# A change to a kernel

A Trainium2 kernel in raw Bass for eight cores. Each change is traced through the code before it is run; then its result is given, and at the end why.

## The inputs

The reference program's inputs, by name, type and shape, before any split over the cores:

~~~text
L0_attn_x: float32 [4, 4096, 2048]
L0_attn_Wq: float32 [2048, 2048]
L0_attn_bq: float32 [2048]
L0_attn_Wk: float32 [2048, 2048]
L0_attn_bk: float32 [2048]
L0_attn_Wv: float32 [2048, 2048]
L0_attn_bv: float32 [2048]
L0_attn_Wo: float32 [2048, 2048]
L0_attn_bo: float32 [2048]
L0_ffn_ln_w: float32 [2048]
L0_ffn_ln_b: float32 [2048]
L0_ffn_W1: float32 [8192, 2048]
L0_ffn_b1: float32 [8192]
L0_ffn_W2: float32 [2048, 8192]
L0_ffn_b2: float32 [2048]
~~~

## The kernel

This version passes the check below. Parts that the changes do not touch are left out, as marked.

~~~python
import math
import numpy as np
import concourse.bass as bass
import concourse.mybir as mybir
F32 = mybir.dt.float32
BF16 = mybir.dt.bfloat16
I32 = mybir.dt.int32
I16 = mybir.dt.int16
I8 = mybir.dt.int8
AF = mybir.ActivationFunctionType
ALU = mybir.AluOpType
AX = mybir.AxisListType
B, S, E, H, D = 4, 4096, 2048, 16, 128
F1 = 8192
T = 2048
KT = E // 128
INVSQ = 1.0 / math.sqrt(D)
EPS = 1e-5
QCLAMP = 2.0 ** -40
EXPMASK = 0x7F800000
INVBASE = 254 << 23
EXPMASK16 = 0x7F80
INVBASE16 = 254 << 7
MAGIC = 12582912.0
RSQ_SEED = 0x5F3759DF
SQ_SEED = 0x1FBD1DF5
GUARD = 1.06
UNITS = ([("V", 0, 0), ("V", 1, 0), ("K", 0, 0), ("Q", 0, 0), ("V", 2, 0), ("K", 1, 0), ("Q", 1, 0),
          ("K", 2, 0), ("Q", 2, 0), ("K", 3, 0), ("Q", 3, 0), ("V", 3, 0)]
         + [("V", 0, 1), ("K", 0, 1), ("K", 1, 1), ("V", 1, 1), ("K", 2, 1), ("K", 3, 1), ("V", 2, 1), ("V", 3, 1)])
PERIODS = [(u, b) for b in range(4) for u in (0, 1)]
for _u in range(2, len(UNITS)):
    PERIODS += [(_u, b) for b in (range(4) if UNITS[_u][2] == 0 else range(4, 8))]
NP_ = len(PERIODS)
NE = 4 * NP_
USLOT = [0, 1, 2] + [k % 2 for k in range(len(UNITS) - 3)]
UUSE = [sum(1 for w in range(u) if USLOT[w] == USLOT[u]) for u in range(len(UNITS))]
ULAST = [max(p for p in range(NP_) if PERIODS[p][0] == u) for u in range(len(UNITS))]
NQ = 128
def period_of(kind, g, b):
    u = UNITS.index((kind, g, 0 if b < 4 else 1))
    return PERIODS.index((u, b))
def pe_order():
    first = [[p for p, (u, b) in enumerate(PERIODS) if u == w] for w in range(len(UNITS))]
    slots = []
    slots += [(first[1][0], s) for s in range(4)]
    for b in (1, 2):
        slots += [(first[u][b], s) for u in (0, 1) for s in (1, 3)]
    slots += [(p, s) for p in first[4] for s in (1, 3)]
    slots += [(first[11][0], 3)] + [(p, s) for p in first[11][1:] + first[12][:1] for s in (1, 3)][:7]
    tiles = {x: 4 + k for k, x in enumerate(slots)}
    due = None
    for p, (u, b) in enumerate(PERIODS):
        for s in range(4):
            if p == 0:
                yield ("T", s)
            yield ("E", 4 * p + s)
            if s == 1 and due is not None:
                yield ("N", due)
                due = None
            if (p, s) in tiles:
                yield ("T", tiles[p, s])
        if UNITS[u][0] != "V":
            due = p
ORDER = list(pe_order())
QAFTER = {}
def _spread():
    slack, done = 0.0, 0
    first = 4 * ULAST[2] + 3
    for n, (what, i) in enumerate(ORDER):
        if what == "E":
            slack += 3.5 - (0.0 if UNITS[PERIODS[i // 4][0]][0] == "V" else 2.4)
            if i < first:
                slack = 0.0
        elif what == "T":
            slack -= 5.0
        elif what == "N":
            slack -= 0.7
        if slack >= 9.3:
            QAFTER[n] = 1
            done += 1
            slack -= 9.3
    return done
QA = _spread()
NC_, ND_ = 16, (8, 5, 3)
NB_ = NQ - QA - NC_ - sum(ND_)
QB = QA + NB_
assert QB % 2 == 0 and QB >= 64
VW = 130
XSLOT = [i % 4 if i < 16 else i % 2 for i in range(32)]
XUSE = [sum(1 for w in range(i) if XSLOT[w] == XSLOT[i]) for i in range(32)]
XPREV = [max([w for w in range(i) if XSLOT[w] == XSLOT[i]], default=None) for i in range(32)]
XLOADS = {j: [i for i in range(32) if XPREV[i] is not None and XPREV[i] - 1 == j] for j in range(-1, 32)}
LASTQ = max(u for u in range(12) if UNITS[u][0] != "V")
def b_chunk(gq):
    return (gq + 1) * NB_ // 64 > gq * NB_ // 64
F1_ORDER = [("F1", 0, 0), ("F1", 0, 1), ("F1", 1, 0), ("F2", 0), ("F1", 1, 1), ("F1", 2, 0), ("F2", 1),
            ("F1", 2, 1), ("F1", 3, 0), ("F2", 2), ("F1", 3, 1), ("F2", 3)]
HALVES = [x[1:] for x in F1_ORDER if x[0] == "F1"]
F2_PARTS = [[(16 * t + e, a) for e in range(16) for a in range(2)] for t in range(3)]
F2_PARTS.append([(48 + 8 * g + e, a) for g in range(2) for a in range(2) for e in range(8)])
F2_SEQ = [x for part in F2_PARTS for x in part]
GSLOT = {(0, 0): 0, (0, 1): 1, (1, 0): 2, (1, 1): 0, (2, 0): 1, (2, 1): 2, (3, 0): 0, (3, 1): 1}
def build():
    nc = bass.Bass("TRN2", target_bir_lowering=False)
    sems = {}
    def sem(name):
        if name not in sems:
            sems[name] = nc.alloc_semaphore(name)
        return sems[name]
    def din(name, shape, dtype=F32):
        return nc.dram_tensor(name, shape, dtype, kind="ExternalInput").ap()
# ... lines 113 to 131 left out
    outT = nc.dram_tensor("outT", [KT, 128, T], F32, kind="ExternalOutput").ap()
    def dtmp(name, shape, dtype):
        return nc.dram_tensor(name, shape, dtype, kind="Internal").ap()
# ... lines 135 to 145 left out
    def const(name, shape, dtype):
        size = int(np.prod(shape[1:])) * (2 if dtype in (BF16, I16) else 4)
        t = nc.alloc_sbuf_tensor_at(name, shape, dtype, offset=top[0])
        top[0] += (size + 31) // 32 * 32
        return t
# ... lines 151 to 155 left out
    bo_s = const("bo_s", [128, KT], F32)
    b1_s = const("b1_s", [128, 64], F32)
    b2_s = const("b2_s", [128, KT], F32)
    boe = const("boe", [128, KT], F32)
# ... lines 160 to 172 left out
    KB = 1024
    def at(name, shape, dtype, kb):
        return nc.alloc_sbuf_tensor_at(name, shape, dtype, offset=R0 + int(kb * KB))
# ... lines 176 to 191 left out
    wos = [at("wo_a", [128, KT, 512], BF16, 64), at("wo_b", [128, KT, 512], BF16, 188)]
# ... lines 193 to 204 left out
    acs = at("acs", [128, 8, 512], F32, 80)
# ... lines 206 to 212 left out
    acl = at("acl", [128, 2, 512], F32, 190)
    h2 = at("h2", [128, 2, 512], BF16, 194)
    fo = at("fo", [128, 512], BF16, 196)
    ob = at("ob", [128, 3, 512], F32, 198)
    psum = nc.alloc_psum_tensor("psum", [128, 8, 512], F32)
    def bk(i):
        return psum[:, i, :]
    def av_part(s):
        return psum[:, 4 + 2 * s:6 + 2 * s, 0:2 * VW].rearrange("p b (j c) -> p b j c", c=VW)
    def at_part(s):
        return psum[:, 4 + 2 * s:6 + 2 * s, 384:512].bitcast(BF16)
    def ln_slot(i):
        return i if i < 16 else 16 + i % 2
    def tp_half(n):
        return psum[:, 5 + n % 2, :].bitcast(BF16)
    def v_evict_count(e):
        a = sum(1 for x in range(e + 1) if UNITS[PERIODS[x // 4][0]][0] == "V")
        return a, e + 1 - a
    EV = [v_evict_count(e) for e in range(NE)]
    def is_v(e):
        return UNITS[PERIODS[e // 4][0]][0] == "V"
    def wait_evicted(eng, e):
        if is_v(e):
            eng.wait_ge(sem("s_vev"), EV[e][0])
        else:
            eng.wait_ge(sem("v_rope"), EV[e][1])
    def wait_stored(eng, p):
        eng.wait_ge(sem(f"st_done{p % 2}"), 16 * (p // 2 + 1))
    NORMS = [i for what, i in ORDER if what == "N"]
    NCOL = {}
# ... lines 243 to 248 left out
    def bcast_mid(a2d, n, m):
        return bass.AP(a2d.tensor, a2d.offset, [a2d.ap[0], [0, n], [1, m]])
    def bcast_in(a2d, n, m):
        return bass.AP(a2d.tensor, a2d.offset, [a2d.ap[0], [1, n], [0, m]])
    def chunk_src(c):
        src = w1h if c < 64 else w2h
        c = c % 64
        return src[c // 2, :, (c % 2) * 2048:(c % 2 + 1) * 2048]
    NQK = sum(1 for e in range(NE) if not is_v(e))
    with nc.Block() as blk:
        @blk.gpsimd
        def _(g):
            g.memset(ones[:], 1.0).then_inc(sem("g_ones"), 1)
            g.dma_start(ident[:], eye).then_inc(sem("c_id"), 16)
            def load_unit(u):
                kind, grp, _ = UNITS[u]
                src = {"V": wv_u, "K": wk_u, "Q": wq_u}[kind]
                s = USLOT[u]
                for k4 in range(4):
                    g.dma_start(wsl[s][:, 4 * k4:4 * k4 + 4, :],
                                src[grp, :, k4 * 2048:(k4 + 1) * 2048]).then_inc(sem(f"w_ld{s}"), 16)
            load_unit(0)
            for dst, src, name in ((bq_s, bqT, "c_bq"), (bk_s, bkT, "c_bk"), (bv_s, bvT, "c_bv"),
                                   (bo_s, boT, "c_bo"), (b1_s, b1T, "c_b1"), (b2_s, b2T, "c_b2")):
                g.dma_start(dst[:], src).then_inc(sem(name), 16)
            g.wait_ge(sem("s_xn"), 1)
            load_unit(1)
            g.wait_ge(sem("s_xn"), 8)
            load_unit(2)
            g.dma_start(cosb[:], cosT[:, 0:T]).then_inc(sem("c_cos"), 16)
            g.dma_start(ssb[:], ssT[:, 0:T]).then_inc(sem("c_ss"), 16)
            def rope_sum(e, nr):
                p = e // 4
                g.wait_ge(sem("v_rope"), nr + 1)
                if e % 4 == 0 and p >= 2:
                    wait_stored(g, p - 2)
                g.tensor_tensor(stage[:, p % 2, e % 4, 0:512], t1[:, nr % 2, :], t2[:, nr % 2, :],
                                ALU.add).then_inc(sem("v_st"), 1)
            after = {}
            for u in range(3, len(UNITS)):
                prev = max(w for w in range(u) if USLOT[w] == USLOT[u])
                after.setdefault(4 * ULAST[prev] + 3, []).append(u)
            nr = 0
            for e in range(NE):
# ... lines 293 to 301 left out
                if e == 4 * ULAST[18] - 1:
# ... lines 303 to 308 left out
                    g.dma_start(nall[:].rearrange("p a b -> p (a b)"), nsrc).then_inc(sem("nm_ld"), 16)
            def load_wo(wu):
                for k4 in range(4):
                    g.dma_start(wos[wu % 2][:, 4 * k4:4 * k4 + 4, :],
                                wo_u[wu, :, k4 * 2048:(k4 + 1) * 2048]).then_inc(sem(f"wo_ld{wu % 2}"), 16)
            g.wait_ge(sem("t_e"), NE)
            load_wo(0)
            g.wait_ge(sem("v_prep"), 16)
            load_wo(1)
            def load_q(c):
                if c >= NQ:
                    return
                g.dma_start(qin[:, c % 2, :], chunk_src(c)).then_inc(sem(f"q_ldp{c % 2}"), 16)
            def after_q(c):
                g.wait_ge(sem("v_q"), c + 1)
                if c % 2 == 1:
                    et, gg = divmod(c // 2 - 32, 2)
                    g.dma_start(w2q[et, :, gg * 4096:(gg + 1) * 4096],
                                qout2[:].rearrange("p a b -> p (a b)")).then_inc(sem("q_st2"), 16)
                load_q(c + 2)
            for c in range(QB, NQ):
                if c == QB + 4:
                    g.wait_ge(sem("t_c"), 16)
                    load_wo(2)
                if c == QB + 8:
                    g.wait_ge(sem("t_c"), 32)
                    load_wo(3)
                after_q(c)
            g.wait_ge(sem("s_c"), 64)
            for r in range(64 + 1):
                if r < 64:
                    tb, et = r // 16, r % 16
                    tok = slice(tb * 512, (tb + 1) * 512)
                    if r == 0:
                        for p in range(8):
                            g.wait_ge(sem(f"ac_st{p}"), 16 * 8)
                        g.wait_ge(sem("xnt_st"), 16 * 4)
                    if r >= 2:
                        g.wait_ge(sem("v_out"), r - 1)
                    g.dma_start(xft[:, r % 2, :], xnT_h[et, :, tok]).then_inc(sem(f"xf_ld{r % 2}"), 16)
                    g.dma_start(acl[:, r % 2, :], acc_h[et, :, tok]).then_inc(sem(f"ac_ld{r % 2}"), 16)
                    if r >= 3:
                        g.wait_ge(sem(f"o_st{r % 3}"), 16 * (r // 3))
                    g.dma_start(ob[:, r % 3, :], xT[et, :, tok]).then_inc(sem(f"xo_ld{r % 3}"), 16)
                if r >= 1:
                    q = r - 1
                    g.wait_ge(sem("v_out"), q + 1)
                    g.dma_start(outT[q % 16, :, (q // 16) * 512:(q // 16 + 1) * 512],
                                ob[:, q % 3, :]).then_inc(sem(f"o_st{q % 3}"), 16)
            for p in range(3):
                g.wait_ge(sem(f"o_st{p}"), 16 * len(range(p, 64, 3)))
        @blk.sync
        def _(sy):
            def load_x(i):
                if XPREV[i] is not None:
                    sy.wait_ge(sem("s_xn"), XPREV[i] + 1)
                sy.dma_start(xb[XSLOT[i]][:], xs[i * 128:(i + 1) * 128, :]).then_inc(sem(f"x_ld{XSLOT[i]}"), 16)
            def load_q(c):
                if c >= QB + 2:
                    return
                if c < 2:
                    sy.wait_ge(sem("t_e"), 4 * ULAST[2] + 4)
                sy.dma_start(qin[:, c % 2, :], chunk_src(c)).then_inc(sem(f"q_ld{c % 2}"), 16)
            def after_q(c):
                sy.wait_ge(sem("v_q"), c + 1)
                if c % 2 == 1:
                    if c < 64:
                        pair = c // 2
                        for s in range(2):
                            dst = w1q[2 * pair + s].rearrange("(a b) x -> b a x", a=2)
                            src = qout[64 * s:64 * s + 64].rearrange("b (a x) o -> b a (x o)", a=2)
                            sy.dma_start(dst, src).then_inc(sem("q_st"), 16)
                    else:
                        et, gg = divmod(c // 2 - 32, 2)
                        sy.dma_start(w2q[et, :, gg * 4096:(gg + 1) * 4096],
                                     qout[:].rearrange("p a b -> p (a b)")).then_inc(sem("q_st"), 32)
                load_q(c + 2)
            def load_head(h):
                s = h % 2
                if h >= 2:
                    sy.wait_ge(sem("t_s"), 64 * (h - 1))
                grp = h // 4
                need = ([period_of("K", grp, b) for b in range(8)] + [period_of("Q", grp, b) for b in range(4)]
                        + [period_of("V", grp, b) for b in range(8)])
                for par in range(2):
                    wait_stored(sy, max(p for p in need if p % 2 == par))
                sy.dma_start(kts[s][:], k_t[h]).then_inc(sem(f"k_ld{s}"), 16)
                sy.dma_start(qts[s][:], q_t[h]).then_inc(sem(f"qh_ld{s}"), 16)
                if h >= 2:
                    sy.wait_ge(sem("t_p"), 64 * (h - 1))
                sy.dma_start(vhs[s][:].rearrange("p a b -> p (a b)"), v_h[h]).then_inc(sem(f"v_ld{s}"), 16)
            def load_head0():
                sy.wait_ge(sem("s_tp"), 64)
                load_head(0)
            for i in [0, 1, 2, 3] + XLOADS[-1]:
                load_x(i)
            c = 0
            for n, (what, i) in enumerate(ORDER):
                if what == "T":
                    for w in XLOADS[i]:
                        load_x(w)
                if what == "E" and i == 4 * ULAST[2] + 3:
                    load_q(0)
                    load_q(1)
                for _ in range(QAFTER.get(n, 0)):
                    after_q(c)
                    c += 1
                for b in range(4):
                    if what == "E" and i == 4 * ULAST[5 + b] + 3:
                        sy.wait_ge(sem("s_tp"), 8 * (b + 1))
                        sy.dma_start(xnT_h[:, :, b * 512:(b + 1) * 512].rearrange("a p t -> p a t"),
# ... lines 420 to 429 left out
            def load_p(m):
                if m >= 1:
                    sy.wait_ge(sem("v_hb"), m)
                sy.dma_start(hf32[:], xs[m * 128:(m + 1) * 128, :]).then_inc(sem("p_ld"), 16)
# ... lines 434 to 448 left out
            assert c == QB
            def load_xlt(tb, kt):
                if kt == 0 and tb >= 2:
                    sy.wait_ge(sem("t_f"), 64 * (tb - 1))
                sy.dma_start(xlt[tb % 2][:, kt, :],
                             xlq_h[tb * 512:(tb + 1) * 512, kt * 128:(kt + 1) * 128],
                             transpose=True).then_inc(sem(f"xl_ld{tb % 2}"), 16)
            def load_w1(f):
                t_, a = HALVES[f // 32]
                ot = a * 32 + f % 32
                if f >= 4:
                    sy.wait_ge(sem("t_f"), f - 3)
                sy.dma_start(w1t[:, f % 4].rearrange("p a b -> p (a b)"),
                             w1q[ot]).then_inc(sem(f"w1_ld{f % 4}"), 16)
            def load_w2(m):
                r, a = F2_SEQ[m]
                et = r % 16
                if m >= 4:
                    sy.wait_ge(sem("t_w2"), m - 3)
                sy.dma_start(w2t[:, m % 4].rearrange("p a b -> p (a b)"),
                             w2q[et, :, a * 4096:(a + 1) * 4096]).then_inc(sem(f"w2_ld{m % 4}"), 16)
            sy.wait_ge(sem("t_p"), 1024)
            sy.wait_ge(sem("v_av"), 64)
            sy.wait_ge(sem("xlq_st"), 16 * 16)
            for kt in range(KT):
                load_xlt(0, kt)
            sy.wait_ge(sem("q_st"), 32 * (QB // 2))
            for f in range(4):
                load_w1(f)
            f = m = 0
            for step in F1_ORDER:
# ... lines 480 to 486 left out
                else:
                    if step[1] == 0:
                        sy.wait_ge(sem("q_st2"), 16 * ((NQ - QB) // 2))
                    for k in range(32):
                        load_w2(m)
# ... lines 492 to 495 left out
        def _(t):
# ... lines 497 to 499 left out
            for what, i in ORDER:
                if what == "T":
                    t.wait_ge(sem("s_xn"), i + 1)
                    for hf in range(2):
                        if ntp >= 2:
                            t.wait_ge(sem("s_tp"), ntp - 1)
                        dst = tp_half(ntp)
                        for k in range(8):
                            col = (hf * 8 + k) * 128
                            mm = t.transpose(dst[:, k * 128:(k + 1) * 128], xnb[:, i % 2, col:col + 128], ident[:])
                        mm.then_inc(sem("t_tp"), 1)
                        ntp += 1
                elif what == "N":
                    k = NORMS.index(i)
                    t.wait_ge(sem("s_sq"), 4 * (k + 1))
                    if k >= 1:
                        t.wait_ge(sem("v_nm"), k)
                    for j in range(4):
                        mm = t.matmul(psum[32 * j:32 * j + 32, 7, :], ones[:, 0:32], sq[:, j, :], start=True, stop=True)
                    mm.then_inc(sem("t_n"), 1)
                else:
                    e = i
                    u, b = PERIODS[e // 4]
                    kind, grp, _ = UNITS[u]
                    s4 = e % 4
                    t.wait_ge(sem(f"w_ld{USLOT[u]}"), 64 * (UUSE[u] + 1))
                    t.wait_ge(sem("s_tp"), 2 * (4 * b + (s4 + 1 if kind == "V" else 4)))
                    if e >= 5:
                        wait_evicted(t, e - 5)
                    w = wsl[USLOT[u]]
                    for kt in range(KT):
                        if kind == "V":
                            mm = t.matmul(bk(e % 5), xnt[:, b % 6, kt, s4 * 128:(s4 + 1) * 128], w[:, kt, :],
                                          start=(kt == 0), stop=(kt == KT - 1))
                        else:
                            mm = t.matmul(bk(e % 5), w[:, kt, s4 * 128:(s4 + 1) * 128], xnt[:, b % 6, kt, :],
                                          start=(kt == 0), stop=(kt == KT - 1))
                    mm.then_inc(sem("t_e"), 1)
            for e in range(NE - 5, NE):
                wait_evicted(t, e)
            def back(gq):
                t.wait_ge(sem("v_an"), gq + 1)
                for j in range(4):
                    mm = t.transpose(at_part(gq % 2)[:, j // 2, (j % 2) * 128:(j % 2 + 1) * 128],
                                     an[:, gq % 2, j, :], ident[:])
                mm.then_inc(sem("t_at"), 1)
            for gp in range(1024 + 2):
                if gp < 1024:
# ... lines 548 to 553 left out
                    for k in range(2):
                        kc = 2 * i + k
                        mm = t.matmul(bk(2 * (gp % 2) + k), kts[h % 2][:, kc * 128:(kc + 1) * 128],
                                      qts[h % 2][:, qb * 512:(qb + 1) * 512], start=True, stop=True)
                    mm.then_inc(sem("t_s"), 1)
                if gp >= 2:
                    gv = gp - 2
                    gq, h, i = gv // 16, gv // 64, gv % 16
                    if gv % 64 == 0:
                        t.wait_ge(sem(f"v_ld{h % 2}"), 16 * (h // 2 + 1))
                    if i == 0 and gq >= 2:
                        t.wait_ge(sem("v_av"), gq - 1)
                    t.wait_ge(sem("s_p"), gv + 1)
                    out = av_part(gq % 2)
                    for k in range(2):
                        kc = 2 * i + k
                        for j in range(4):
                            mm = t.matmul(out[:, j // 2, j % 2, 0:D + 1],
                                          pt[:, gv % 6, k * 512 + j * 128:k * 512 + (j + 1) * 128],
                                          vhs[h % 2][:, kc, 0:D + 1],
                                          start=(kc == 0 and j % 2 == 0), stop=(kc == 31 and j % 2 == 1))
                    mm.then_inc(sem("t_p"), 1)
                    if i == 11 and gq >= 1:
                        back(gq - 1)
            def bias_part(wu):
                if wu == 0:
                    t.wait_ge(sem("c_bv"), 16)
                if wu < 2:
                    t.wait_ge(sem("v_av"), 64)
                else:
                    t.wait_ge(sem("v_boe"), wu - 1)
                for e4 in range(4):
                    for kt in range(KT):
                        mm = t.matmul(psum[:, 6 + wu % 2, e4:e4 + 1], wos[wu % 2][:, kt, e4 * 128:(e4 + 1) * 128],
                                      bv_s[:, kt:kt + 1], start=(kt == 0), stop=(kt == KT - 1))
                mm.then_inc(sem("t_bv"), 1)
            for wu in range(4):
                t.wait_ge(sem(f"wo_ld{wu % 2}"), 64 * (wu // 2 + 1))
                w = wos[wu % 2]
                if wu > 0:
                    bias_part(wu)
                for tb in range(4):
                    for e4 in range(4):
                        n = wu * 16 + tb * 4 + e4
                        if n < 4:
                            t.wait_ge(sem("s_p"), 1024)
                        elif n < 6:
                            t.wait_ge(sem("v_av"), 63)
                        if wu == 0:
                            t.wait_ge(sem("v_av"), 61 + tb)
                        if n >= 6:
                            t.wait_ge(sem("s_c"), n - 5)
                        for kt in range(KT):
                            mm = t.matmul(bk(n % 6), w[:, kt, e4 * 128:(e4 + 1) * 128],
                                          av[:, kt, tb * 512:(tb + 1) * 512],
                                          start=(kt == 0), stop=(kt == KT - 1))
                        mm.then_inc(sem("t_c"), 1)
                        if n == 1:
                            back(63)
                        if n == 3:
                            bias_part(0)
            RING = [6, 7, 4, 5, 0, 1, 2, 3]
            ev = []
            f = m = 0
            def wait_bank(n):
                if n < 2:
                    t.wait_ge(sem("v_boe"), 3 + n)
                elif n < 8:
                    t.wait_ge(sem("s_c"), 59 + n - 2)
                else:
                    kind, k = ev[n - 8]
                    t.wait_ge(sem("s_e1" if kind == "F1" else "s_e2"), k + 1)
            for step in F1_ORDER:
                if step[0] == "F1":
                    tb = step[1]
                    t.wait_ge(sem(f"xl_ld{tb % 2}"), 256 * (tb // 2 + 1))
                    for _ in range(32):
                        n = len(ev)
                        wait_bank(n)
                        t.wait_ge(sem(f"w1_ld{f % 4}"), 16 * (f // 4 + 1))
                        for kt in range(KT):
                            mm = t.matmul(bk(RING[n % 8]), w1t[:, f % 4, kt, :], xlt[tb % 2][:, kt, :],
                                          start=(kt == 0), stop=(kt == KT - 1))
                        mm.then_inc(sem("t_f"), 1)
                        ev.append(("F1", f))
                        f += 1
                else:
                    tb = step[1]
                    first = len(ev)
                    for r, a in F2_PARTS[tb]:
# ... lines 644 to 649 left out
                        for k in range(32):
                            mm = t.matmul(bk(RING[n % 8]), w2t[:, m % 4, k, :], gsl[GSLOT[(tb, a)]][:, k, :],
                                          start=(a == 0 and k == 0), stop=(a == 1 and k == 31))
                        mm.then_inc(sem("t_w2"), 1)
                        m += 1
        @blk.scalar
        def _(sc):
            def normalize(i):
                sc.wait_ge(sem("v_ln"), i + 1)
                if i >= 2:
                    sc.wait_ge(sem("t_tp"), 2 * (i - 1))
                sc.activation(xnb[:, i % 2, :], xb[XSLOT[i]][:], AF.Identity,
                              bias=stt[:, ln_slot(i), 5:6], scale=stt[:, ln_slot(i), 4:5]).then_inc(sem("s_xn"), 1)
            def square(e, k):
                if k == 0:
                    sc.wait_ge(sem("c_bq"), 16)
                    sc.wait_ge(sem("c_bk"), 16)
                sc.wait_ge(sem("t_e"), e + 1)
                if k % 4 == 0 and k >= 4:
                    sc.wait_ge(sem("t_n"), k // 4)
                kind, grp, _ = UNITS[PERIODS[e // 4][0]]
                h = 4 * grp + e % 4
                sc.activation(sq[:, k % 4, :], bk(e % 5), AF.Square,
                              bias=(bk_s if kind == "K" else bq_s)[:, h:h + 1]).then_inc(sem("s_sq"), 1)
            def store_kq(p):
                kind, grp, _ = UNITS[PERIODS[p][0]]
                b = PERIODS[p][1]
                sc.wait_ge(sem("v_st"), EV[4 * p + 3][1])
                dst = (k_t if kind == "K" else q_t)[4 * grp:4 * grp + 4, :, b * 512:(b + 1) * 512]
                sc.dma_start(dst.rearrange("h d t -> d h t"),
                             stage[:, p % 2, :, 0:512]).then_inc(sem(f"st_done{p % 2}"), 16)
# ... lines 681 to 683 left out
            for what, i in ORDER:
                if what == "T":
                    b = i // 4
                    for hf in range(2):
# ... lines 688 to 692 left out
                        sc.activation(xnt[:, b % 6, 8 * hf:8 * hf + 8, (i % 4) * 128:(i % 4 + 1) * 128],
                                      tp_half(ntp).rearrange("p (a c) -> p a c", c=128),
                                      AF.Copy).then_inc(sem("s_tp"), 1)
                        ntp += 1
                    if i + 1 < 32:
                        normalize(i + 1)
                elif what == "E":
                    e = i
                    if is_v(e):
# ... lines 702 to 705 left out
                        if e % 4 == 0 and (p < 2 or UNITS[PERIODS[p - 2][0]][0] != "V"):
                            if p == 0:
                                sc.wait_ge(sem("g_ones"), 1)
                            sc.activation(stage[:, p % 2].rearrange("p a (j c) -> p a j c", c=VW)[:, :, :, D:VW],
                                          ones[:, 0:32].rearrange("p (a j c) -> p a j c", a=4, j=4),
                                          AF.Copy).then_inc(sem("s_on"), 1)
                            non += 1
                            sc.wait_ge(sem("s_on"), non)
                        sc.activation(stage[:, p % 2, :, (e % 4) * VW:(e % 4) * VW + D],
                                      bk(e % 5).rearrange("p (a d) -> p a d", d=128),
                                      AF.Copy).then_inc(sem("s_vev"), 1)
                        nv += 1
                        if e % 4 == 3:
# ... lines 719 to 726 left out
                    if e % 4 == 2 and held is not None:
                        store_kq(held)
                        held = None
                    if e % 4 == 3 and not is_v(e):
                        held = e // 4
            assert held is None
            sc.wait_ge(sem("v_cn"), 1)
            for gp in range(1024):
                h = gp // 64
                sc.wait_ge(sem("t_s"), gp + 1)
                if gp >= 6:
                    sc.wait_ge(sem("t_p"), gp - 5)
                sc.activation(pt[:, gp % 6, :], psum[:, 2 * (gp % 2):2 * (gp % 2) + 2, :].rearrange("p a b -> p (a b)"),
                              AF.Exp, bias=cneg[:, h:h + 1], scale=INVSQ).then_inc(sem("s_p"), 1)
            for n in range(64):
                wu, tb, e4 = n // 16, (n // 4) % 4, n % 4
                et = wu * 4 + e4
                if n % 16 == 0:
                    sc.wait_ge(sem("v_boe"), wu + 1)
                sc.wait_ge(sem("t_c"), n + 1)
                if n >= 8:
                    sc.wait_ge(sem(f"ac_st{n % 8}"), 16 * (n // 8))
                sc.activation(acs[:, n % 8, :], bk(n % 6), AF.Identity, bias=boe[:, et:et + 1]).then_inc(sem("s_c"), 1)
                sc.wait_ge(sem("s_c"), n + 1)
                sc.dma_start(acc_h[et, :, tb * 512:(tb + 1) * 512],
                             acs[:, n % 8, :]).then_inc(sem(f"ac_st{n % 8}"), 16)
            RING = [6, 7, 4, 5, 0, 1, 2, 3]
            sc.wait_ge(sem("c_b1"), 16)
            sc.wait_ge(sem("c_b2"), 16)
            n = f = r = 0
            for step in F1_ORDER:
                if step[0] == "F1":
                    half = step[1:]
                    hidx = HALVES.index(half)
                    gs = gsl[GSLOT[half]]
                    before = [x for x in HALVES[:hidx] if GSLOT[x] == GSLOT[half]]
                    for j in range(32):
                        pr = (f // 2) % 2
                        sc.wait_ge(sem("t_f"), f + 1)
                        ot = half[1] * 32 + j
                        sc.activation(g1[:, pr, f % 2, :], bk(RING[n % 8]), AF.Identity,
                                      bias=b1_s[:, ot:ot + 1]).then_inc(sem("s_e1"), 1)
                        f += 1
                        n += 1
# ... lines 771 to 780 left out
                else:
                    for et in range(16):
# ... lines 783 to 785 left out
                        sc.activation(h2[:, r % 2, :], bk(RING[n % 8]), AF.Identity,
                                      bias=b2_s[:, et:et + 1]).then_inc(sem("s_e2"), 1)
                        r += 1
                        n += 1
        @blk.vector
        def _(v):
            own = [0]
            def mark(ins):
                ins.then_inc(sem("v_own"), 1)
                own[0] += 1
            def mine():
                v.wait_ge(sem("v_own"), own[0])
# ... lines 798 to 813 left out
            def stats(x, k, w):
                for j in range(4):
                    ins = v.bn_stats(bst[:, k, j, :], x[:, j * 512:(j + 1) * 512])
                mark(ins)
                mine()
                mark(v.bn_aggr(stt[:, w, 0:2], bst[:, k].rearrange("p a b -> p (a b)")))
                mine()
                rstd(stt[:, w], stt[:, w, 1:2])
            def layernorm(i):
                w = ln_slot(i)
                v.wait_ge(sem(f"x_ld{XSLOT[i]}"), 16 * (XUSE[i] + 1))
                if i >= 2:
                    v.wait_ge(sem("s_xn"), i - 1)
                stats(xb[XSLOT[i]], i % 2, w)
                v.scalar_tensor_tensor(stt[:, w, 5:6], stt[:, w, 0:1], -1.0, stt[:, w, 4:5],
                                       ALU.mult, ALU.mult).then_inc(sem("v_ln"), 1)
            def quant(c):
                k = c % 2
                x = qin[:, k, :]
                x3 = x.rearrange("p (j o) -> p j o", o=64)
                if c < QB + 2:
                    v.wait_ge(sem(f"q_ld{k}"), 16 * (c // 2 + 1))
                else:
                    v.wait_ge(sem(f"q_ldp{k}"), 16 * ((c - QB - 2) // 2 + 1))
                mark(v.tensor_reduce(qam[:], x.rearrange("p (j o) -> p o j", o=64), AX.X, ALU.max,
                                     apply_absolute_value=True))
                mine()
                mark(v.tensor_single_scalar(qsc[:].bitcast(I32), qam[:].bitcast(I32), EXPMASK, ALU.bitwise_and))
                mine()
                mark(v.tensor_scalar(qsc[:], qsc[:], QCLAMP, 2.0 ** -6, ALU.max, ALU.mult))
                mine()
                mark(v.tensor_scalar(qiv[:].bitcast(I32), qsc[:].bitcast(I32), -1, INVBASE, ALU.mult, ALU.add))
                mine()
                x8 = qin[:, k, 0:512].bitcast(I8).rearrange("p (j o) -> p j o", o=64)
                mark(v.tensor_tensor(x8, x3, bcast_mid(qiv[:], 32, 64), ALU.mult))
                mine()
                if c < QB:
                    dst = qout
                    if k == 0 and c >= 2:
                        v.wait_ge(sem("q_st"), 32 * (c // 2))
                else:
                    dst = qout2
                    if k == 0 and c >= QB + 2:
                        v.wait_ge(sem("q_st2"), 16 * ((c - QB) // 2))
                v.tensor_tensor(dst[:, :, k * 64:(k + 1) * 64], x8, bcast_mid(qsc[:], 32, 64),
                                ALU.mult).then_inc(sem("v_q"), 1)
            def rope_products(e, nr):
# ... lines 861 to 880 left out
                v.scalar_tensor_tensor(t2[64:128, k, :], psum[0:64, e % 5, :], bias[0:64, h:h + 1],
                                       ssb[0:64, cols], ALU.add, ALU.mult).then_inc(sem("v_rope"), 1)
            def guard():
                v.wait_ge(sem("nm_ld"), 16)
# ... lines 885 to 900 left out
            for n, (what, i) in enumerate(ORDER):
# ... lines 902 to 907 left out
                elif what == "N":
                    k = NORMS.index(i)
                    v.wait_ge(sem("t_n"), k + 1)
                    col = NCOL[i]
                    v.tensor_reduce(nmax[:, col:col + 1], bk(7), AX.X, ALU.max).then_inc(sem("v_nm"), 1)
                for _ in range(QAFTER.get(n, 0)):
                    quant(c)
                    c += 1
                if what == "E" and i == 4 * ULAST[18] + 3:
                    guard()
            def prep(m, part):
                w = 16 + m % 2
                hb3 = hb[:].rearrange("p (j b) -> p j b", b=64)
                if part == 0:
                    v.wait_ge(sem("p_ld"), 16 * (m + 1))
                    mine()
                    mark(v.tensor_scalar(xp[:], hf32[:], stt[:, m, 4:5], stt[:, m, 5:6], ALU.mult, ALU.add))
                    mine()
                    stats(xp, m % 2, w)
                    mark(v.scalar_tensor_tensor(stt[:, w, 5:6], stt[:, w, 0:1], -1.0, stt[:, w, 4:5],
                                                ALU.mult, ALU.mult))
                elif part == 1:
                    if m == 0:
                        v.wait_ge(sem("c_lnw"), 16)
                        v.wait_ge(sem("c_lnb"), 16)
                    mine()
                    mark(v.tensor_scalar(hf32[:], xp[:], stt[:, w, 4:5], stt[:, w, 5:6], ALU.mult, ALU.add))
                    mine()
                    mark(v.tensor_tensor(hf32[:], hf32[:], lnw[:], ALU.mult))
                elif part == 2:
                    mine()
                    v.tensor_tensor(hb[:], hf32[:], lnb[:], ALU.add).then_inc(sem("v_hb"), 1)
                    v.wait_ge(sem("v_hb"), m + 1)
                    mark(v.tensor_reduce(pam[:, 0:64], hb[:].rearrange("p (j b) -> p b j", b=64), AX.X, ALU.max,
                                         apply_absolute_value=True))
                else:
                    mine()
                    mark(v.tensor_single_scalar(psc[:, 0:64].bitcast(I16), pam[:, 0:64].bitcast(I16), EXPMASK16,
                                                ALU.bitwise_and))
                    mine()
                    mark(v.tensor_scalar(psc[:, 0:64], psc[:, 0:64], QCLAMP, 2.0 ** -6, ALU.max, ALU.mult))
                    mine()
                    mark(v.tensor_scalar(piv[:, 0:64].bitcast(I16), psc[:, 0:64].bitcast(I16), -1, INVBASE16,
                                         ALU.mult, ALU.add))
                    mine()
                    mark(v.tensor_tensor(hb3, hb3, bcast_mid(piv[:, 0:64], 32, 64), ALU.mult))
                    mine()
                    mark(v.tensor_scalar(hb[:], hb[:], MAGIC, MAGIC, ALU.add, ALU.subtract))
                    mine()
                    mark(v.tensor_scalar(hb[:], hb[:], 127.0, None, ALU.min))
                    mine()
                    if m >= 1:
                        v.wait_ge(sem("xlq_st"), 16 * m)
                    v.tensor_tensor(xq[:].rearrange("p (j b) -> p j b", b=64), hb3,
                                    bcast_mid(psc[:, 0:64], 32, 64), ALU.mult).then_inc(sem("v_prep"), 1)
            def normalize(gq):
                s = gq % 2
                v.wait_ge(sem("t_p"), 16 * (gq + 1))
                got = av_part(s)
                r4 = rec[:, s, :].rearrange("p (b j) -> p b j", b=2)
                mark(v.reciprocal(r4, got[:, :, :, D]))
                mine()
                if gq >= 2:
                    v.wait_ge(sem("t_at"), gq - 1)
                rb = bass.AP(r4.tensor, r4.offset, [r4.ap[0], [2, 2], [1, 2], [0, D]])
                v.tensor_tensor(an[:, s].rearrange("p (b j) d -> p b j d", b=2), got[:, :, :, 0:D], rb,
                                ALU.mult).then_inc(sem("v_an"), 1)
            def keep(gq):
                h, qb = gq // 4, gq % 4
                v.wait_ge(sem("t_at"), gq + 1)
                v.tensor_copy(av[:, h, qb * 512:(qb + 1) * 512].rearrange("p (b q) -> p b q", b=2),
                              at_part(gq % 2)).then_inc(sem("v_av"), 1)
            for gq in range(64):
                if b_chunk(gq):
                    quant(c)
                    c += 1
                if gq >= 1:
                    keep(gq - 1)
                prep(gq // 4, gq % 4)
                normalize(gq)
            keep(63)
            assert c == QB
            v.wait_ge(sem("c_bo"), 16)
            for wu in range(4):
                v.wait_ge(sem("t_bv"), wu + 1)
                v.tensor_tensor(boe[:, wu * 4:wu * 4 + 4], psum[:, 6 + wu % 2, 0:4], bo_s[:, wu * 4:wu * 4 + 4],
                                ALU.add).then_inc(sem("v_boe"), 1)
                for _ in range(NC_ // 4):
                    quant(c)
                    c += 1
            def gquant(hidx, quarter):
                x = gsl[GSLOT[HALVES[hidx]]][:, :, quarter * 128:(quarter + 1) * 128]
                if quarter == 0:
                    v.wait_ge(sem("s_g"), 16 * (hidx + 1))
                mark(v.tensor_single_scalar(gtmp[:].bitcast(I16), x.bitcast(I16), 0x7FFF, ALU.bitwise_and))
                for half in (16, 8, 4, 2):
                    mine()
                    mark(v.tensor_tensor(gtmp[:, 0:half, :], gtmp[:, 0:half, :], gtmp[:, half:2 * half, :], ALU.max))
                mine()
                mark(v.tensor_tensor(pam[:], gtmp[:, 0, :], gtmp[:, 1, :], ALU.max))
                mine()
                mark(v.tensor_single_scalar(psc[:].bitcast(I16), pam[:].bitcast(I16), EXPMASK16, ALU.bitwise_and))
                mine()
                mark(v.tensor_scalar(psc[:], psc[:], QCLAMP, 2.0 ** -6, ALU.max, ALU.mult))
                mine()
                mark(v.tensor_scalar(piv[:].bitcast(I16), psc[:].bitcast(I16), -1, INVBASE16, ALU.mult, ALU.add))
                mine()
                mark(v.tensor_tensor(x, x, bcast_mid(piv[:], 32, 128), ALU.mult))
                mine()
                mark(v.tensor_scalar(x, x, MAGIC, MAGIC, ALU.add, ALU.subtract))
                mine()
                mark(v.tensor_scalar(x, x, 127.0, None, ALU.min))
                mine()
                v.tensor_tensor(x, x, bcast_mid(psc[:], 32, 128), ALU.mult).then_inc(sem("v_gq"), 1)
            def epilogue(r):
                v.wait_ge(sem(f"ac_ld{r % 2}"), 16 * (r // 2 + 1))
                v.wait_ge(sem(f"xo_ld{r % 3}"), 16 * (r // 3 + 1))
                mark(v.tensor_tensor(ob[:, r % 3, :], ob[:, r % 3, :], acl[:, r % 2, :], ALU.add))
                v.wait_ge(sem("s_e2"), r + 1)
                v.wait_ge(sem(f"xf_ld{r % 2}"), 16 * (r // 2 + 1))
                if r >= 1:
                    v.wait_ge(sem("v_out"), r)
                mark(v.tensor_tensor(fo[:], xft[:, r % 2, :], h2[:, r % 2, :], ALU.add))
                mine()
                v.tensor_tensor(ob[:, r % 3, :], fo[:], ob[:, r % 3, :], ALU.add).then_inc(sem("v_out"), 1)
            waiting = []
            hidx = r = 0
            for step in F1_ORDER:
                if step[0] == "F1":
                    for x in waiting:
                        gquant(*x)
                    if hidx < len(ND_):
                        for _ in range(ND_[hidx]):
                            quant(c)
                            c += 1
                    waiting = [(hidx, q) for q in range(4)]
                    hidx += 1
                else:
                    need = max(HALVES.index((step[1], a)) for a in range(2))
                    while waiting and waiting[0][0] <= need:
                        gquant(*waiting.pop(0))
                    for et in range(16):
# ... lines 1050 to 1054 left out
PERM = np.arange(E).reshape(64, 2, 16).transpose(2, 1, 0).reshape(-1)
_ROPE_BASE = 10000.0
def _rope_tables():
    inv_freq = 1.0 / _ROPE_BASE ** (np.arange(0, D, 2, dtype=np.float32) / D)
    pos = np.arange(S, dtype=np.float32)
    freqs = np.outer(pos, inv_freq)
    emb = np.concatenate([freqs, freqs], axis=-1)
    cos = np.cos(emb).astype(np.float32)
    sin = np.sin(emb).astype(np.float32)
    ss = np.concatenate([sin[:, :64], -sin[:, 64:]], axis=1)
    return cos, ss
def _units(w):
    return np.ascontiguousarray(w.T.reshape(KT, 128, 4, 512).transpose(2, 1, 0, 3).reshape(4, 128, KT * 512))
def _cols(b):
    return np.ascontiguousarray(b.reshape(-1, 128).T)
def _stage(inputs, core, shared, cos, ss):
    b, h = core // 2, core % 2
    x = inputs["L0_attn_x"]
    perm = np.concatenate([np.arange(h * T, (h + 1) * T), np.arange((1 - h) * T, (2 - h) * T)])
    d = dict(shared)
    d["xs"] = np.ascontiguousarray(x[b][perm][:, PERM])
    d["xT"] = np.ascontiguousarray(x[b, h * T:(h + 1) * T][:, PERM].T.reshape(KT, 128, T))
    d["cosT"] = np.ascontiguousarray(cos[perm].T)
    d["ssT"] = np.ascontiguousarray(ss[perm].T)
    return d
# ... lines 1080 to 1113 left out
~~~

## The check

Each version is built for the chip and then run in the instruction-level simulator with its race detector on. The run must end, and the outputs must be finite and agree with the reference within bounds. A version can fail by a data race, a semaphore race, a deadlock, NaN or inf, wrong values, a read of memory that it has not written, or a refusal by the build. The simulator fills memory that was never written with NaN and refuses most reads of bytes that still belong to an earlier tile.

## Change 1, to the kernel above

~~~diff
--- before.py
+++ after.py
@@ -28,7 +28,7 @@
 UNITS = ([("V", 0, 0), ("V", 1, 0), ("K", 0, 0), ("Q", 0, 0), ("V", 2, 0), ("K", 1, 0), ("Q", 1, 0),
           ("K", 2, 0), ("Q", 2, 0), ("K", 3, 0), ("Q", 3, 0), ("V", 3, 0)]
          + [("V", 0, 1), ("K", 0, 1), ("K", 1, 1), ("V", 1, 1), ("K", 2, 1), ("K", 3, 1), ("V", 2, 1), ("V", 3, 1)])
-PERIODS = [(u, b) for b in range(4) for u in (0, 1)]
+PERIODS = [(0, 0), (0, 1), (1, 0), (1, 1), (0, 2), (1, 2), (0, 3), (1, 3)]
 for _u in range(2, len(UNITS)):
     PERIODS += [(_u, b) for b in (range(4) if UNITS[_u][2] == 0 else range(4, 8))]
 NP_ = len(PERIODS)
@@ -42,18 +42,19 @@
     return PERIODS.index((u, b))
 def pe_order():
     first = [[p for p, (u, b) in enumerate(PERIODS) if u == w] for w in range(len(UNITS))]
-    slots = []
-    slots += [(first[1][0], s) for s in range(4)]
-    for b in (1, 2):
-        slots += [(first[u][b], s) for u in (0, 1) for s in (1, 3)]
-    slots += [(p, s) for p in first[4] for s in (1, 3)]
-    slots += [(first[11][0], 3)] + [(p, s) for p in first[11][1:] + first[12][:1] for s in (1, 3)][:7]
-    tiles = {x: 4 + k for k, x in enumerate(slots)}
+    slots = [(first[1][b], s) for b in (0, 1) for s in (1, 3)]
+    slots += [(first[u][2], s) for u in (0, 1) for s in (1, 3)]
+    slots += [(first[u][b], 3) for u in (2, 3) for b in (1, 3)]
+    slots += [(p, 3) for p in first[4]]
+    slots += [(p, 3) for p in first[11]]
+    slots += [(first[12][0], 3), (first[12][1], 2), (first[12][2], 0), (first[12][2], 3)]
+    tiles = {x: 8 + k for k, x in enumerate(slots)}
     due = None
+    yield ("T", 0)
     for p, (u, b) in enumerate(PERIODS):
         for s in range(4):
-            if p == 0:
-                yield ("T", s)
+            if 4 * p + s + 1 < 8:
+                yield ("T", 4 * p + s + 1)
             yield ("E", 4 * p + s)
             if s == 1 and due is not None:
                 yield ("N", due)
@@ -82,10 +83,12 @@
             slack -= 9.3
     return done
 QA = _spread()
-NC_, ND_ = 16, (8, 5, 3)
+NC_, ND_ = 8, (8, 5, 5)
 NB_ = NQ - QA - NC_ - sum(ND_)
 QB = QA + NB_
 assert QB % 2 == 0 and QB >= 64
+CRING = [0, 1, 2, 3, 4, 5, 7]
+RING = [1, 2, 3, 4, 5, 7, 0, 6]
 VW = 130
 XSLOT = [i % 4 if i < 16 else i % 2 for i in range(32)]
 XUSE = [sum(1 for w in range(i) if XSLOT[w] == XSLOT[i]) for i in range(32)]
@@ -265,15 +268,16 @@
                 src = {"V": wv_u, "K": wk_u, "Q": wq_u}[kind]
                 s = USLOT[u]
                 for k4 in range(4):
+                    done = sem("w_first") if u == 0 and k4 < 2 else sem(f"w_ld{s}")
                     g.dma_start(wsl[s][:, 4 * k4:4 * k4 + 4, :],
-                                src[grp, :, k4 * 2048:(k4 + 1) * 2048]).then_inc(sem(f"w_ld{s}"), 16)
+                                src[grp, :, k4 * 2048:(k4 + 1) * 2048]).then_inc(done, 16)
             load_unit(0)
             for dst, src, name in ((bq_s, bqT, "c_bq"), (bk_s, bkT, "c_bk"), (bv_s, bvT, "c_bv"),
                                    (bo_s, boT, "c_bo"), (b1_s, b1T, "c_b1"), (b2_s, b2T, "c_b2")):
                 g.dma_start(dst[:], src).then_inc(sem(name), 16)
-            g.wait_ge(sem("s_xn"), 1)
+            g.wait_ge(sem("s_xn"), 4)
             load_unit(1)
-            g.wait_ge(sem("s_xn"), 8)
+            g.wait_ge(sem("s_xn"), 10)
             load_unit(2)
             g.dma_start(cosb[:], cosT[:, 0:T]).then_inc(sem("c_cos"), 16)
             g.dma_start(ssb[:], ssT[:, 0:T]).then_inc(sem("c_ss"), 16)
@@ -327,10 +331,10 @@
                                 qout2[:].rearrange("p a b -> p (a b)")).then_inc(sem("q_st2"), 16)
                 load_q(c + 2)
             for c in range(QB, NQ):
-                if c == QB + 4:
+                if c == QB + NC_ // 4:
                     g.wait_ge(sem("t_c"), 16)
                     load_wo(2)
-                if c == QB + 8:
+                if c == QB + NC_ // 2:
                     g.wait_ge(sem("t_c"), 32)
                     load_wo(3)
                 after_q(c)
@@ -400,7 +404,10 @@
             def load_head0():
                 sy.wait_ge(sem("s_tp"), 64)
                 load_head(0)
-            for i in [0, 1, 2, 3] + XLOADS[-1]:
+            load_x(0)
+            load_x(1)
+            sy.wait_ge(sem("w_first"), 32)
+            for i in [2, 3] + XLOADS[-1]:
                 load_x(i)
             c = 0
             for n, (what, i) in enumerate(ORDER):
@@ -522,7 +529,9 @@
                     u, b = PERIODS[e // 4]
                     kind, grp, _ = UNITS[u]
                     s4 = e % 4
-                    t.wait_ge(sem(f"w_ld{USLOT[u]}"), 64 * (UUSE[u] + 1))
+                    if u == 0:
+                        t.wait_ge(sem("w_first"), 32)
+                    t.wait_ge(sem(f"w_ld{USLOT[u]}"), 64 * (UUSE[u] + 1) - (32 if USLOT[u] == 0 else 0))
                     t.wait_ge(sem("s_tp"), 2 * (4 * b + (s4 + 1 if kind == "V" else 4)))
                     if e >= 5:
                         wait_evicted(t, e - 5)
@@ -578,13 +587,10 @@
             def bias_part(wu):
                 if wu == 0:
                     t.wait_ge(sem("c_bv"), 16)
-                if wu < 2:
                     t.wait_ge(sem("v_av"), 64)
-                else:
-                    t.wait_ge(sem("v_boe"), wu - 1)
                 for e4 in range(4):
                     for kt in range(KT):
-                        mm = t.matmul(psum[:, 6 + wu % 2, e4:e4 + 1], wos[wu % 2][:, kt, e4 * 128:(e4 + 1) * 128],
+                        mm = t.matmul(psum[:, 6, 4 * wu + e4:4 * wu + e4 + 1], wos[wu % 2][:, kt, e4 * 128:(e4 + 1) * 128],
                                       bv_s[:, kt:kt + 1], start=(kt == 0), stop=(kt == KT - 1))
                 mm.then_inc(sem("t_bv"), 1)
             for wu in range(4):
@@ -597,14 +603,14 @@
                         n = wu * 16 + tb * 4 + e4
                         if n < 4:
                             t.wait_ge(sem("s_p"), 1024)
-                        elif n < 6:
-                            t.wait_ge(sem("v_av"), 63)
+                        elif n < 7:
+                            t.wait_ge(sem("v_av"), 63 + n // 6)
                         if wu == 0:
                             t.wait_ge(sem("v_av"), 61 + tb)
-                        if n >= 6:
-                            t.wait_ge(sem("s_c"), n - 5)
+                        if n >= 7:
+                            t.wait_ge(sem("s_c"), n - 6)
                         for kt in range(KT):
-                            mm = t.matmul(bk(n % 6), w[:, kt, e4 * 128:(e4 + 1) * 128],
+                            mm = t.matmul(bk(CRING[n % 7]), w[:, kt, e4 * 128:(e4 + 1) * 128],
                                           av[:, kt, tb * 512:(tb + 1) * 512],
                                           start=(kt == 0), stop=(kt == KT - 1))
                         mm.then_inc(sem("t_c"), 1)
@@ -612,14 +618,13 @@
                             back(63)
                         if n == 3:
                             bias_part(0)
-            RING = [6, 7, 4, 5, 0, 1, 2, 3]
             ev = []
             f = m = 0
             def wait_bank(n):
-                if n < 2:
-                    t.wait_ge(sem("v_boe"), 3 + n)
+                if n < 7:
+                    t.wait_ge(sem("s_c"), max(k for k in range(64) if CRING[k % 7] == RING[n]) + 1)
                 elif n < 8:
-                    t.wait_ge(sem("s_c"), 59 + n - 2)
+                    t.wait_ge(sem("v_boe"), 1)
                 else:
                     kind, k = ev[n - 8]
                     t.wait_ge(sem("s_e1" if kind == "F1" else "s_e2"), k + 1)
@@ -741,16 +746,13 @@
             for n in range(64):
                 wu, tb, e4 = n // 16, (n // 4) % 4, n % 4
                 et = wu * 4 + e4
-                if n % 16 == 0:
-                    sc.wait_ge(sem("v_boe"), wu + 1)
                 sc.wait_ge(sem("t_c"), n + 1)
                 if n >= 8:
                     sc.wait_ge(sem(f"ac_st{n % 8}"), 16 * (n // 8))
-                sc.activation(acs[:, n % 8, :], bk(n % 6), AF.Identity, bias=boe[:, et:et + 1]).then_inc(sem("s_c"), 1)
+                sc.activation(acs[:, n % 8, :], bk(CRING[n % 7]), AF.Copy).then_inc(sem("s_c"), 1)
                 sc.wait_ge(sem("s_c"), n + 1)
                 sc.dma_start(acc_h[et, :, tb * 512:(tb + 1) * 512],
                              acs[:, n % 8, :]).then_inc(sem(f"ac_st{n % 8}"), 16)
-            RING = [6, 7, 4, 5, 0, 1, 2, 3]
             sc.wait_ge(sem("c_b1"), 16)
             sc.wait_ge(sem("c_b2"), 16)
             n = f = r = 0
@@ -983,15 +985,19 @@
                     c += 1
                 if gq >= 1:
                     keep(gq - 1)
-                prep(gq // 4, gq % 4)
-                normalize(gq)
+                if gq == 0:
+                    normalize(0)
+                    prep(0, 0)
+                else:
+                    prep(gq // 4, gq % 4)
+                    normalize(gq)
             keep(63)
             assert c == QB
-            v.wait_ge(sem("c_bo"), 16)
             for wu in range(4):
-                v.wait_ge(sem("t_bv"), wu + 1)
-                v.tensor_tensor(boe[:, wu * 4:wu * 4 + 4], psum[:, 6 + wu % 2, 0:4], bo_s[:, wu * 4:wu * 4 + 4],
-                                ALU.add).then_inc(sem("v_boe"), 1)
+                if wu == 3:
+                    v.wait_ge(sem("c_bo"), 16)
+                    v.wait_ge(sem("t_bv"), 4)
+                    v.tensor_tensor(boe[:], psum[:, 6, 0:16], bo_s[:], ALU.add).then_inc(sem("v_boe"), 1)
                 for _ in range(NC_ // 4):
                     quant(c)
                     c += 1
@@ -1020,9 +1026,12 @@
                 mine()
                 v.tensor_tensor(x, x, bcast_mid(psc[:], 32, 128), ALU.mult).then_inc(sem("v_gq"), 1)
             def epilogue(r):
+                if r == 0:
+                    v.wait_ge(sem("v_boe"), 1)
                 v.wait_ge(sem(f"ac_ld{r % 2}"), 16 * (r // 2 + 1))
                 v.wait_ge(sem(f"xo_ld{r % 3}"), 16 * (r // 3 + 1))
-                mark(v.tensor_tensor(ob[:, r % 3, :], ob[:, r % 3, :], acl[:, r % 2, :], ALU.add))
+                mark(v.scalar_tensor_tensor(ob[:, r % 3, :], acl[:, r % 2, :], boe[:, r % 16:r % 16 + 1],
+                                            ob[:, r % 3, :], ALU.add, ALU.add))
                 v.wait_ge(sem("s_e2"), r + 1)
                 v.wait_ge(sem(f"xf_ld{r % 2}"), 16 * (r // 2 + 1))
                 if r >= 1:
~~~

### Trace

Step 1. The hunks, in order.
- `PERIODS[0:8]` reordered; `slots` and `tiles` rebuilt; `T` runs one tile ahead of `E`.
- `NC_, ND_` become `8, (8, 5, 5)`; `CRING` and `RING` become globals.
- GpSimd: half of unit 0 signals `w_first`; `s_xn` waits become 4 and 10; `load_wo` moves to QB+2 and QB+4.
- Sync: `load_x(2)` onward waits for `w_first`. PE: `w_ld0` thresholds drop by 32.
- `bias_part`: bank 6, columns 4·wu onward; C matmuls ring over 7 banks; `wait_bank` rewritten.
- ScalarE: `acs` written by `Copy`, without `boe`. VectorE: gq 0 order swapped, one `boe` add at wu 3, `boe` added in `epilogue`.

Step 2. Does each tile get one `T` before it is read? Tiles 0–7 come from `T 0` and `T(4p+s+1)`. The slots number 4+4+4+4+4+4 = 24, giving tiles 8–31. Tiles 8–11 fall at periods 2 and 3, 12–15 at 4 and 5, 16–19 at 9, 11, 13, 15, 20–23 at 16–19, 24–27 at 44–47, and 28–31 at 48 s3, 49 s2, 50 s0, 50 s3. The positions rise with the tile number. Period 4 (b=2) needs `s_tp` 18 at its first evict, and tile 8 stands at period 2. Period 51 (b=7) needs tile 31 at s4=3, and tile 31 stands in period 50. Every need precedes its use.

Step 3. `xnt[:, b % 6]`: tile 24 reuses b=0's slot, last read by PE in period 44; `T 24` follows E 179 there. Tile 28 reuses b=1's slot, last read in period 45, and stands at 48. The ScalarE wait before that copy is left out, but the placements are no earlier than those it served. Tile 16 moves from period 16 to 9. Could slot 4 lie over `wsl[2]`, read until period 11? `load_q` waits on `4 * ULAST[2] + 4` for `qin`, which has the 16 KiB of one weight slot and lives long after; that points to `qin` lying over `wsl[2]`, and `qin` cannot share with an `xnt` slot live through period 79. The addresses are left out; the printed lines suggest no overlap.

Step 4. Start-up cycle? GpSimd issues unit 0 without a wait, so `w_first` reaches 32 and Sync loads x 2, 3, 4. PE runs T0, T1, E0, T2. T1 needs `s_xn` 2, from `normalize(1)` after T0's copies. `normalize(2)` needs `t_tp` 2, already issued by T0. Unit 1 waits for `s_xn` 4, which T2's turn gives before E1; PE first needs unit 1 at E8. Unit 2 waits for `s_xn` 10, given at T8 after E9, and is needed at E32. No cycle.

Step 5. Counts on slot 0: unit 0 gives `w_ld0` 32, and E0 waits for 32 and for `w_first` 32. Unit 3 has `UUSE` 1: 128−32 = 96 = 32+64. Each wait asks for the full total, so partial DMA counts cannot meet it, as the Trainium skill's DMA page demands. `ULAST[0]`, `ULAST[1]` stay 6 and 7, so later weight loads keep their gates.

Step 6. Do the chunk counts close? From E47 on the slack gains 1.1·177 + 3.5·96 = 530.7, loses 45·0.7 = 31.5 and fifteen `T` at 5.0 (T17–T31), leaving 424.2; over 9.3 that is QA = 45. NB = 128−45−8−18 = 57, at most 64, so `b_chunk` covers it; QB = 102, even. GpSimd handles 26 chunks, so 13 stores, and Sync waits for 16·13. VectorE does 8 in the wu loop and 18 by the third half, before F2. Closed.

Step 7. C-phase deadlock? VectorE reaches `t_bv` 4 after quants QB..QB+5. `load_wo(3)` needs `t_c` 32 and `v_q` QB+4, both available. Quants QB+4 and QB+5 need loads issued after `load_wo(2)`, that is after `t_c` 16, which ScalarE no longer delays on `v_boe`. PE then reaches `bias_part(3)`. `load_wo(2)` overwrites `wos[0]` after `t_c` 16; `bias_part(0)` precedes that increment on PE, whose matmuls complete in order.

Step 8. Bank 6: four bias groups use disjoint columns, each closed before the next opens. The Trainium skill's PSUM page says `first_mm` clears bits over the bank and not data, so the 12 earlier columns survive. `bias_part(0)` waits for `v_av` 64, after `keep(63)` read banks 6 and 7. The single VectorE read follows `t_bv` 4. C tiles skip bank 6.

Step 9. Seven-bank ring: n=4, 5 use banks 4, 5 after `v_av` 63. n=6 uses bank 7 with 63+1 = 64. n=7 returns to bank 0 after `s_c` 1; n=63 uses bank 0 after `s_c` 57, tile 56's copy. `wait_bank(0)` wants bank 1, last k=57, `s_c` 58; n=5 wants bank 7, k=62, 63; n=6 wants bank 0, k=63, 64; n=7 wants bank 6 and `v_boe` 1. ScalarE reads the same `RING`. No bank conflict.

Step 10. With `v_boe` gone, may ScalarE write `acs` (80–96 KiB) too early? n=0 now follows `t_c` 1 alone, which carries `v_av` 61 and all earlier PE reads, so keys, queries, values and `pt` are finished. VectorE may still run `prep(15, 3)`. `load_wo(1)`, waiting for `v_prep` 16, suggests prep buffers near 188 KiB, but those addresses are left out. This remains the weakest point. Quant QB lost its `t_bv` wait, yet `keep(63)` waited for `t_at` 64, behind all attention matmuls.

Step 11. Values: `acs` is now the raw product. The epilogue forms (acl + boe) + ob with column `r % 16`, equal to wu·4+e4 for that et; r=0 waits for `v_boe` 1, which orders the same-engine read. The operands are legal: SBUF tensors and a [128,1] scalar, all from partition 0. `c_bo` is still awaited before the add. For gq 0, `normalize(0)` waits for `t_p` 16 and `mine()`, and `prep(0, 0)` still waits for `p_ld` and `mine()`; neither feeds the other.

Step 12. No fault was met. The riskiest new access is the earlier `acs` write, covered for keys, queries, values and `pt` by `sc.wait_ge(sem("t_c"), n + 1)`; an unseen overlap with a prep buffer would undo it. The forecast is a pass.

Verdict before the run: it passes the check (chance of passing: 82 in 100).

### Result

The version passed the check.

## Why change 1 passed

A near version failed with a semaphore race:

~~~text
SemaphoreRace: SP (I-1212) waits for semaphore $102 w_ld0 >= 32, which can be met by Pool (I-120) (incremented it to 16), Pool (I-121) (incremented it to 32) and also by Pool (I-122) (incremented it to 48), Pool (I-123) (incremented it to 64): on hardware the wait may pass after either.
~~~

From that version to this one:

~~~diff
--- before.py
+++ after.py
@@ -269,6 +269,7 @@
                 s = USLOT[u]
                 for k4 in range(4):
+                    done = sem("w_first") if u == 0 and k4 < 2 else sem(f"w_ld{s}")
                     g.dma_start(wsl[s][:, 4 * k4:4 * k4 + 4, :],
-                                src[grp, :, k4 * 2048:(k4 + 1) * 2048]).then_inc(sem(f"w_ld{s}"), 16)
+                                src[grp, :, k4 * 2048:(k4 + 1) * 2048]).then_inc(done, 16)
             load_unit(0)
             for dst, src, name in ((bq_s, bqT, "c_bq"), (bk_s, bkT, "c_bk"), (bv_s, bvT, "c_bv"),
@@ -406,5 +407,5 @@
             load_x(0)
             load_x(1)
-            sy.wait_ge(sem("w_ld0"), 32)
+            sy.wait_ge(sem("w_first"), 32)
             for i in [2, 3] + XLOADS[-1]:
                 load_x(i)
@@ -529,5 +530,7 @@
                     kind, grp, _ = UNITS[u]
                     s4 = e % 4
-                    t.wait_ge(sem(f"w_ld{USLOT[u]}"), 64 * (UUSE[u] + 1))
+                    if u == 0:
+                        t.wait_ge(sem("w_first"), 32)
+                    t.wait_ge(sem(f"w_ld{USLOT[u]}"), 64 * (UUSE[u] + 1) - (32 if USLOT[u] == 0 else 0))
                     t.wait_ge(sem("s_tp"), 2 * (4 * b + (s4 + 1 if kind == "V" else 4)))
                     if e >= 5:
~~~

The start-up count is where this could most easily have broken. Sync holds back `load_x(2)` until half of unit 0's weights are in, and a wait on half of a shared count is unsafe when the increments it does not count are ordered neither after the wait nor after the increments it counts.

The near version shows it. Its four loads (I-120 to I-123) all raised `w_ld0`, and SP I-1212 waited for 32 of the 64 to which those four raise it. The message says that I-120 and I-121 can meet that wait and so can I-122 and I-123.

The deciding rule is in the message and on the Trainium skill's DMA page: the engines of a DMA finish independently, so a partial count on a semaphore shared by DMAs in flight does not say which data landed.

Here `done = sem("w_first") if u == 0 and k4 < 2 else sem(f"w_ld{s}")` gives the first two loads their own semaphore, whose whole total is 32. Sync waits for that total. PE waits for `w_first` 32 and `w_ld0` 32 at unit 0, and for 128−32 = 96 at unit 3, again full totals.

In the near version PE still waited for 64 before reading weights, and the printed Sync wait only paces x loads. A wrong value on a chip from that wait is therefore not shown; not run.

The trace in hindsight. The forecast was right. Step 5 decided it: 32, 32 and 96 are full totals, so the near version's race cannot arise.

Step 3 is false in "an `xnt` slot live through period 79": slot 4 holds only b=4, last read in period 76. Its conclusion survives, since `qin` is loaded after E47.

The counts in step 6 (QA 45, NB 57, QB 102, 13 stores) and the ring in step 9 recount correctly. Step 3's `qin` address and step 10's prep buffers rested on left-out lines. The pass settles, for the simulator, that the earlier `acs` write and the earlier tile 16 meet no reported overlap.

To carry over. When a wait is added for the first part of a group of DMAs that share a semaphore, check that the part, unless the increments of the rest are ordered after that wait or after the part's own increments, has its own semaphore and is awaited at its full total, and that every later threshold on the old semaphore drops by the counts moved away.
